# Narrow down-projection for the last three expert slot tiles, and a finer-grained hand-over of the last tile's second hidden half between PE, ACT and DVE

A Trainium2 kernel in raw Bass, reviewed for correctness before it was run.

## The reference

~~~python
import numpy as np
import jax
import jax.numpy as jnp
def _softmax(x, axis=-1):
    return jax.nn.softmax(x, axis=axis)
def _gelu(x):
    return jax.nn.gelu(x, approximate=True)
def _silu(x):
    return jax.nn.silu(x)
def _sigmoid(x):
    return jax.nn.sigmoid(x)
def _layernorm(x, axis=-1, eps=1e-05):
    m = jnp.mean(x, axis=axis, keepdims=True)
    v = jnp.var(x, axis=axis, keepdims=True)
    return (x - m) / jnp.sqrt(v + eps)
def _scatter_add(tgt, idx, src, axis=0):
    return tgt.at[idx].add(src)
def _segment_sum(src, seg, n):
    return jax.ops.segment_sum(src, seg, n)
kernel_name = 'mk_vit_tower_cls_d1_tok_img1024_r4_cda388'
def setup_inputs(seed: int=0):
    np.random.seed(seed)
    _w = jnp.asarray
    def _rec_inputs():
        import jax
        import jax.numpy as jnp
        _rk = jax.random.key(seed)
        x = -0.00016672 + 0.999947 * jax.random.normal(jax.random.fold_in(_rk, 1), (32, 3, 96, 96), jnp.float32)
        cls_tok = 0.02 * jax.random.normal(jax.random.fold_in(_rk, 5), (1, 1, 256), jnp.float32)
        return (x, cls_tok)
    x, cls_tok = _rec_inputs()
    def _L0_tok_setup():
        import jax, jax.numpy as jnp
        import numpy as np
        PATCH = 16
        key = jax.random.key(seed)
        k1, k2, k3 = jax.random.split(key, 3)
        B, C, H, Wd = (64, 3, 96, 96)
        patch_dim = C * PATCH * PATCH
        embed_dim = 256
        x = jax.random.normal(k1, (B, C, H, Wd), dtype=jnp.float32)
        W = jax.random.normal(k2, (embed_dim, patch_dim), dtype=jnp.float32) * patch_dim ** (-0.5)
        b = jax.random.normal(k3, (embed_dim,), dtype=jnp.float32) * 0.01
        return {'x': x, 'W': W, 'b': b}
    _L0_tok_all = _L0_tok_setup()
    _L0_tok_in = {k: v for k, v in _L0_tok_all.items() if k in ('W', 'b')}
    del _L0_tok_all
    def _L0_attn_setup():
        import jax, jax.numpy as jnp
        import numpy as np
        B, S, D, H = (4, 512, 256, 4)
        HD = D // H
        def _reference_tuple_inner(hidden_states, Wq, Wk, Wv, Wo, bo, betas, mem, z):
            b, s, d = hidden_states.shape
            h = betas.shape[1]
            hd = d // h
            def split(x):
                return x.reshape(b, s, h, hd).transpose(0, 2, 1, 3)
            q = split(hidden_states @ Wq.T)
            k = split(hidden_states @ Wk.T)
            v = split(hidden_states @ Wv.T)
            aw = jnp.einsum('bhqd,bhkd->bhqk', q, k)
            causal = jnp.tril(jnp.ones((s, s), bool))
            aw = jnp.where(causal, aw, jnp.finfo(aw.dtype).min)
            p = jax.nn.softmax(aw, axis=-1)
            attn = jnp.einsum('bhqk,bhkd->bhqd', p, v)
            sq = jax.nn.elu(q) + 1.0
            sk = jax.nn.elu(k) + 1.0
            A_mem = jnp.einsum('bhsd,hde->bhse', sq, mem) / (jnp.einsum('bhsd,hdo->bhso', sq, z) + 1e-06)
            g = jax.nn.sigmoid(betas)
            out = g * A_mem + (1.0 - g) * attn
            delta = jnp.einsum('bhsd,hde->bhse', sk, mem) / (jnp.einsum('bhsd,hdo->bhso', sk, z) + 1e-06)
            mem_new = mem + jnp.einsum('bhsd,bhse->hde', sk, v - delta) / b
            z_new = z + jnp.mean(jnp.sum(sk, axis=2), axis=0)[:, :, None]
            out = out.transpose(0, 2, 1, 3).reshape(b, s, d)
            out = out @ Wo.T + bo
            return (out, mem_new, z_new)
        key = jax.random.key(seed)
        ks = jax.random.split(key, 6)
        s = 0.02
        return {'hidden_states': jax.random.normal(ks[0], (B, S, D), jnp.float32), 'Wq': jax.random.normal(ks[1], (D, D), jnp.float32) * s, 'Wk': jax.random.normal(ks[2], (D, D), jnp.float32) * s, 'Wv': jax.random.normal(ks[3], (D, D), jnp.float32) * s, 'Wo': jax.random.normal(ks[4], (D, D), jnp.float32) * s, 'bo': jnp.zeros((D,), jnp.float32), 'betas': jax.random.normal(ks[5], (1, H, 1, 1), jnp.float32), 'mem': jnp.zeros((H, HD, HD), jnp.float32), 'z': jnp.zeros((H, HD, 1), jnp.float32)}
    _L0_attn_all = _L0_attn_setup()
    _L0_attn_in = {k: v for k, v in _L0_attn_all.items() if k in ('Wq', 'Wk', 'Wv', 'Wo', 'bo', 'betas', 'mem', 'z')}
    del _L0_attn_all
    def _L0_ffn_setup():
        import jax, jax.numpy as jnp
        import numpy as np
        D_MODEL = 256
        N_EXPERTS = 8
        TOP_K = 2
        HIDDEN = 4 * D_MODEL
        key = jax.random.key(seed)
        ks = jax.random.split(key, 6)
        B, S = (2, 512)
        x = jax.random.normal(ks[0], (B, S, D_MODEL), dtype=jnp.float32)
        shared_w1 = jax.random.normal(ks[1], (HIDDEN, D_MODEL), dtype=jnp.float32) * 0.02
        shared_w2 = jax.random.normal(ks[2], (D_MODEL, HIDDEN), dtype=jnp.float32) * 0.02
        experts_w1 = jax.random.normal(ks[3], (N_EXPERTS, HIDDEN, D_MODEL), dtype=jnp.float32) * 0.02
        experts_w2 = jax.random.normal(ks[4], (N_EXPERTS, D_MODEL, HIDDEN), dtype=jnp.float32) * 0.02
        gate_w = jax.random.normal(ks[5], (N_EXPERTS, D_MODEL), dtype=jnp.float32) * 0.02
        return {'x': x, 'shared_w1': shared_w1, 'shared_w2': shared_w2, 'experts_w1': experts_w1, 'experts_w2': experts_w2, 'gate_w': gate_w}
    _L0_ffn_all = _L0_ffn_setup()
    _L0_ffn_in = {k: v for k, v in _L0_ffn_all.items() if k in ('shared_w1', 'shared_w2', 'experts_w1', 'experts_w2', 'gate_w')}
    del _L0_ffn_all
    return {'x': x, 'cls_tok': cls_tok, 'L0_tok_W': _L0_tok_in['W'], 'L0_tok_b': _L0_tok_in['b'], 'L0_attn_Wq': _L0_attn_in['Wq'], 'L0_attn_Wk': _L0_attn_in['Wk'], 'L0_attn_Wv': _L0_attn_in['Wv'], 'L0_attn_Wo': _L0_attn_in['Wo'], 'L0_attn_bo': _L0_attn_in['bo'], 'L0_attn_betas': _L0_attn_in['betas'], 'L0_attn_mem': _L0_attn_in['mem'], 'L0_attn_z': _L0_attn_in['z'], 'L0_ffn_shared_w1': _L0_ffn_in['shared_w1'], 'L0_ffn_shared_w2': _L0_ffn_in['shared_w2'], 'L0_ffn_experts_w1': _L0_ffn_in['experts_w1'], 'L0_ffn_experts_w2': _L0_ffn_in['experts_w2'], 'L0_ffn_gate_w': _L0_ffn_in['gate_w']}
def reference(x, cls_tok, L0_tok_W, L0_tok_b, L0_attn_Wq, L0_attn_Wk, L0_attn_Wv, L0_attn_Wo, L0_attn_bo, L0_attn_betas, L0_attn_mem, L0_attn_z, L0_ffn_shared_w1, L0_ffn_shared_w2, L0_ffn_experts_w1, L0_ffn_experts_w2, L0_ffn_gate_w):
    import jax
    import jax.numpy as jnp
    def _L0_tok_ref(x, W, b):
        import jax, jax.numpy as jnp
        import numpy as np
        PATCH = 16
        B, C, H, Wd = x.shape
        ph = pw = PATCH
        gh, gw = (H // ph, Wd // pw)
        patches = x.reshape(B, C, gh, ph, gw, pw)
        patches = patches.transpose(0, 2, 4, 1, 3, 5).reshape(B, gh * gw, C * ph * pw)
        out = jnp.einsum('bnp,dp->bnd', patches, W) + b
        return out
    def _L0_attn_ref(hidden_states, Wq, Wk, Wv, Wo, bo, betas, mem, z):
        import jax, jax.numpy as jnp
        import numpy as np
        B, S, D, H = (4, 512, 256, 4)
        HD = D // H
        def _reference_tuple_inner(hidden_states, Wq, Wk, Wv, Wo, bo, betas, mem, z):
            b, s, d = hidden_states.shape
            h = betas.shape[1]
            hd = d // h
            def split(x):
                return x.reshape(b, s, h, hd).transpose(0, 2, 1, 3)
            q = split(hidden_states @ Wq.T)
            k = split(hidden_states @ Wk.T)
            v = split(hidden_states @ Wv.T)
            aw = jnp.einsum('bhqd,bhkd->bhqk', q, k)
            causal = jnp.tril(jnp.ones((s, s), bool))
            aw = jnp.where(causal, aw, jnp.finfo(aw.dtype).min)
            p = jax.nn.softmax(aw, axis=-1)
            attn = jnp.einsum('bhqk,bhkd->bhqd', p, v)
            sq = jax.nn.elu(q) + 1.0
            sk = jax.nn.elu(k) + 1.0
            A_mem = jnp.einsum('bhsd,hde->bhse', sq, mem) / (jnp.einsum('bhsd,hdo->bhso', sq, z) + 1e-06)
            g = jax.nn.sigmoid(betas)
            out = g * A_mem + (1.0 - g) * attn
            delta = jnp.einsum('bhsd,hde->bhse', sk, mem) / (jnp.einsum('bhsd,hdo->bhso', sk, z) + 1e-06)
            mem_new = mem + jnp.einsum('bhsd,bhse->hde', sk, v - delta) / b
            z_new = z + jnp.mean(jnp.sum(sk, axis=2), axis=0)[:, :, None]
            out = out.transpose(0, 2, 1, 3).reshape(b, s, d)
            out = out @ Wo.T + bo
            return (out, mem_new, z_new)
        return _reference_tuple_inner(hidden_states, Wq, Wk, Wv, Wo, bo, betas, mem, z)[0]
    def _L0_ffn_ref(x, shared_w1, shared_w2, experts_w1, experts_w2, gate_w):
        import jax, jax.numpy as jnp
        import numpy as np
        D_MODEL = 256
        N_EXPERTS = 8
        TOP_K = 2
        HIDDEN = 4 * D_MODEL
        B, S, D = x.shape
        T = B * S
        x_flat = x.reshape(T, D)
        shared = jnp.einsum('td,dh->th', x_flat, shared_w1.T)
        shared = jnp.einsum('th,hd->td', jax.nn.silu(shared), shared_w2.T)
        gate_logits = x_flat @ gate_w.T
        top_k_gates, top_k_idx = jax.lax.top_k(gate_logits, TOP_K)
        top_k_gates = jax.nn.softmax(top_k_gates, axis=1)
        gates = jnp.zeros((T, N_EXPERTS), dtype=x.dtype)
        gates = gates.at[jnp.arange(T)[:, None], top_k_idx].set(top_k_gates)
        h = jnp.einsum('td,ehd->teh', x_flat, experts_w1)
        expert_out = jnp.einsum('teh,edh->ted', jax.nn.silu(h), experts_w2)
        selected = jnp.einsum('ted,te->td', expert_out, gates)
        return (shared + selected).reshape(B, S, D)
    h = _L0_tok_ref(x, L0_tok_W, L0_tok_b)
    h = jnp.concatenate([jnp.broadcast_to(cls_tok, (h.shape[0], 1, h.shape[2])), h], axis=1)
    h = h + _L0_attn_ref(_layernorm(h, axis=-1), L0_attn_Wq, L0_attn_Wk, L0_attn_Wv, L0_attn_Wo, L0_attn_bo, L0_attn_betas, L0_attn_mem, L0_attn_z)
    h = h + _L0_ffn_ref(_layernorm(h, axis=-1), L0_ffn_shared_w1, L0_ffn_shared_w2, L0_ffn_experts_w1, L0_ffn_experts_w2, L0_ffn_gate_w)
    return h
_drawn_inputs = setup_inputs
def setup_inputs(seed=0):
    import zlib
    import numpy as np
    out = dict(_drawn_inputs(seed))
    spreads = {'L0_attn_bo': (0.0, 2.0), 'L0_attn_mem': (0.0, 0.1), 'L0_attn_z': (0.0, 0.1)}
    factors = {'cls_tok': 60.097,
     'L0_attn_Wk': 64.0,
     'L0_attn_Wv': 64.0,
     'L0_ffn_shared_w1': 8.0,
     'L0_ffn_shared_w2': 8.0,
     'L0_ffn_experts_w1': 23.279,
     'L0_ffn_experts_w2': 8.0,
     'L0_ffn_gate_w': 22.898}
    for name, (base, spread) in spreads.items():
        noise = np.random.default_rng([zlib.crc32(name.encode()), seed]).standard_normal(out[name].shape)
        drawn = base * np.exp(spread * noise) if base else spread * noise
        out[name] = jnp.asarray(drawn.astype(out[name].dtype))
    for name, factor in factors.items():
        out[name] = (out[name] * factor).astype(out[name].dtype)
    return out
~~~

## The kernel before

This version passed the check below.

Parts that the change does not touch are left out, as marked.

~~~python
from contextlib import ExitStack
import concourse.bass as bass
from concourse import mybir
ALU = mybir.AluOpType
ACT = mybir.ActivationFunctionType
F32 = mybir.dt.float32
F16 = mybir.dt.float16
U32 = mybir.dt.uint32
I32 = mybir.dt.int32
AX_X = mybir.AxisListType.X
P = 128
IMAGES, SEQ, D = 32, 37, 256
PER_TILE = 3
T = PER_TILE * SEQ
NT = -(-IMAGES // PER_TILE)
TOKENS = IMAGES * SEQ
LAST = TOKENS - (NT - 1) * T
HEADS, HD = 4, 64
KC = D // P
PATCH = 768
PC = PATCH // P
EXPERTS, HIDDEN = 8, 1024
HC = HIDDEN // P
SLOT_TILES = (2 * TOKENS + EXPERTS * (P - 1)) // P
EPS = 1e-5
ROUND = 1.5 * 2.0 ** 23
X_SCALE, W_SCALE, H_SCALE, G_SCALE = 64.0, 64.0, 16.0, 2.0 ** 14
CHUNK = 1024
CHUNKS = 4
UP_CHUNKS = 2
ACT_HI = 8
EW = CHUNKS * 2 * CHUNK
STAGES = 6
EARLY = 4
EMBED_PARTS = 3
WARM = 37
RING = 7
PATCH_RING = 3
ROWS = 4
POOL_ROWS = 5
DVE_XLN = (0, 1, 2, NT - 2)
PRODUCTS = ((0, 0, 0), (0, 0, 1), (0, 1, 0), (0, 1, 1), (1, 0, 0), (1, 0, 1))
UNITS = 10
UNIT = -(-TOKENS // UNITS)
def build(nc, patches, w_embed, embed_bias, w_qk, w_v, w_o, out_bias, betas, mem_z, w_ffn, w_gate,
          ident, ident16, causal, before, valid, token_id, dummy_id, lower, iota, steps, out):
    x_rows = nc.dram_tensor("x_rows", [NT * T, 2 * D], F16, kind="Internal").ap()
    with ExitStack() as ctx:
        def sb(name, shape, dt=F32):
            return ctx.enter_context(nc.sbuf_tensor(name, shape, dt))
        def sem(name):
            return ctx.enter_context(nc.semaphore(name))
        bank = [ctx.enter_context(nc.psum_tensor(f"bank{i}", [P, 512], F32)) for i in range(8)]
# ... lines 54 to 102 left out
        PATCH_CHUNK = EARLY * CHUNKS + used[0] // CHUNK
# ... lines 104 to 216 left out
        beta_exp = sem("beta_exp")
        mem_scaled = sem("mem_scaled")
        gate_hi = sem("gate_hi")
        gate_pair_ready = sem("gate_pair_ready")
        ones_ready = sem("ones_ready")
        dve_step = sem("dve_step")
        members_ready = sem("members_ready")
        ranks_ready = sem("ranks_ready")
        tile_values_ready = sem("tile_values_ready")
        tables_ready = sem("tables_ready")
        inverse_ready = sem("inverse_ready")
        slots_known = sem("slots_known")
        experts_known = sem("experts_known")
        proj_hi = sem("proj_hi")
        proj_lo = sem("proj_lo")
        w_hi = sem("w_hi")
        w_lo = sem("w_lo")
        slot_rows_in = [sem(f"slot_rows_in{i}") for i in range(4)]
        x_turned = sem("x_turned")
        x_t_ready = sem("x_t_ready")
        hid_ready = sem("hid_ready")
        hid_acted = sem("hid_acted")
        hi_ready = sem("hi_ready")
        lo_ready = sem("lo_ready")
        y_ready = sem("y_ready")
        y_half = sem("y_half")
        y_scaled = sem("y_scaled")
        shared_out = [sem(f"shared_out{i}") for i in range(3)]
        added = sem("added")
        def staged(eng, c):
            eng.wait_ge(stage_in[c % STAGES], 16 * (c // STAGES + 1))
        NCHUNK = (EXPERTS + 1) * CHUNKS
        STEPS = NT + 5
        STEP_CHUNKS = [0, 0, 0, 1, 1, 1, 1, 1, 1, 1, 1, 1]
        STEP_CHUNKS += [0] * (STEPS - len(STEP_CHUNKS))
        FRONT_CHUNKS = sum(STEP_CHUNKS)
        DRAIN_CHUNKS = 4
        assert FRONT_CHUNKS + DRAIN_CHUNKS <= EARLY * CHUNKS
        def chunks_at(step):
            if not 0 <= step < STEPS:
                return range(0)
            first = sum(STEP_CHUNKS[:step])
            return range(first, first + STEP_CHUNKS[step])
        LATE_SHARED = [0, 0, 0, 0, 1, 1, 1, 2, 2, 2]
        LATE_SLOT = [2, 2, 2, 2, 2, 2, 2]
        LATE_COUNTS = LATE_SHARED + LATE_SLOT
        assert FRONT_CHUNKS + DRAIN_CHUNKS + sum(LATE_COUNTS) == NCHUNK
        def late_at(n):
            if n >= len(LATE_COUNTS):
# ... lines 266 to 281 left out
        def embed_bank(t):
            if t == 1:
                return bank[1][0:T, D:2 * D]
            return bank[3 if t == 2 else 4][0:T, 0:D]
        def y_place(j):
            return 2 if j == SLOT_TILES - 1 else j % 2
        block = ctx.enter_context(nc.Block())
        def rows_bank(t):
            return bank[3] if t < NT - 3 else bank[0]
        def logits_in(t):
            at = bank[1] if t <= NT - 7 else bank[6]
            return at[0:T, D:D + 2 * EXPERTS]
        def up_bank(n, half_):
            return 1 + 4 * half_ if n < UNITS else 2 * (n % 2) + half_
        def down_bank(n):
# ... lines 297 to 304 left out
        def _(sp):
# ... lines 306 to 318 left out
            for part_ in range(EMBED_PARTS):
                each = PC // EMBED_PARTS
                sp.dma_start(s_we[:, part_ * each:(part_ + 1) * each].rearrange("p a b -> p (a b)"),
                             w_embed[:, part_ * each * D:(part_ + 1) * each * D]
                             ).then_inc(embed_in[part_], 16)
            sp.dma_start(s_eb[0:T], embed_bias).then_inc(bias_in, 16)
            load_patches(1)
# ... lines 326 to 331 left out
            for dst, src in ((s_causal[0:T], causal), (s_id, ident), (s_beta, betas),
                             (s_mem_z.rearrange("p a b -> p (a b)"), mem_z),
                             (s_wo.rearrange("p a b -> p (a b)"), w_o),
                             (s_wg.rearrange("p a b -> p (a b)"), w_gate)):
                sp.dma_start(dst, src).then_inc(attn_in, 16)
            load_patches(4)
            for dst, src in ((s_before[0:T], before), (s_valid[0:T], valid), (s_tid[0:T], token_id),
                             (s_dummy[:], dummy_id), (s_lower[0:T], lower), (s_iota[:], iota),
                             (s_steps[0:T], steps)):
                sp.dma_start(dst, src).then_inc(route_in, 16)
            sp.wait_ge(dummy_zero, 1)
            sp.dma_start(out[TOKENS:TOKENS + P], y[:, 2]).then_inc(dummy_out, 16)
# ... lines 344 to 361 left out
        def _(pe):
# ... lines 363 to 482 left out
            def logits(t):
# ... lines 484 to 499 left out
                mm.then_inc(logits_ready, 1)
            def turn(src):
                for q in range(4):
                    mm = nc.tensor.transpose(bank[4][:].bitcast(F16)[:, q * P:(q + 1) * P],
# ... lines 504 to 528 left out
            def shared_down(n, half_):
                pe.wait_ge(lo_ready, 2 * n + half_ + 1)
                if half_ == 0:
                    if n == 0:
# ... lines 533 to 589 left out
            turn_xln(s)
            mix_values(s - 3)
            def ranks():
                pe.wait_ge(members_ready, 1)
                pe.wait_ge(attn_ready, NT)
                pe.wait_ge(route_in, 7 * 16)
                pe.wait_ge(ones_ready, 1)
                flat = bank[7][0:T, 0:(NT + 1) * 8]
                nc.tensor.matmul(flat, s_before[0:T, :], member[0:T].rearrange("p a b -> p (a b)"),
                                 start=True, stop=False)
                for t in range(NT):
                    later = flat[:, (t + 1) * 8:].rearrange("p (a b) -> p a b", b=8)
                    src = member[0:T, t:t + 1, :].broadcast_to([T, NT - t, 8])
                    mm = nc.tensor.matmul(later, ones[0:T, :], src, start=False, stop=(t == NT - 1))
                mm.then_inc(ranks_ready, 1)
            def inverse():
                pe.wait_ge(tables_ready, 1)
                pe.wait_ge(tile_values_ready, 1)
                for a in range(2 * NT):
                    mm = nc.tensor.matmul(bank[7][:, 0:5 * SLOT_TILES], in_row[0:T, a],
                                          in_tile[0:T, a].rearrange("p c b -> p (c b)"),
                                          start=(a == 0), stop=(a == 2 * NT - 1))
                mm.then_inc(inverse_ready, 1)
            def narrow_chunk(n, b, base, c):
                if c % 4 == 0:
                    pe.wait_ge(lo_ready, 2 * n + c // 4 + 1)
                at = base + 2 * KC * CHUNK + c * 2 * D
                for hid, w in ((hid_hi, 0), (hid_hi, 1), (hid_lo, 0)):
                    mm = nc.tensor.matmul(bank[5 + b][:, 0:D], hid[:, b, c * P:(c + 1) * P],
                                          weights[:, bass.ds(at + w * D, D)],
                                          start=(c == 0 and hid is hid_hi and w == 0),
                                          stop=(c == HC - 1 and hid is hid_lo))
                if c == HC - 1:
                    mm.then_inc(y_ready, 1)
            turn_prob(NT - 4)
            turn_rows(NT - 7)
            project_qk(NT - 2)
            logits(NT - 7)
            turn_attn(NT - 5)
            scores(NT - 3)
            project_v(NT - 2)
            project_out(NT - 5)
            turn_xln(NT - 1)
            mix_values(NT - 4)
            turn_rows(NT - 6)
            turn_prob(NT - 3)
            logits(NT - 6)
            project_qk(NT - 1)
            turn_attn(NT - 4)
# ... lines 639 to 678 left out
                if n == 8:
                    inverse()
                shared_up(n, 0)
                if n == 4:
                    ranks()
                shared_up(n, 1)
            base_of = {}
            def know(j):
                base_of[j] = nc.values_load_multi_w_load_instructions(
                    expert_of[0:1, j:j + 1], engines=[mybir.EngineType.PE], min_val=EW, max_val=EXPERTS * EW,
                    skip_runtime_bounds_check_because="an expert's number is clamped to 1..EXPERTS where "
                                                      "expert_of is written")[1][0]
            def rows_of(j):
                pe.wait_ge(slot_rows_in[j % 4], 16 * (j // 4 + 1))
                if j == 0:
                    pe.wait_ge(h2_ready, NT)
                turn(slot_rows[:, j % 4])
            shared_down(UNITS - 2, 0)
            rows_of(0)
            shared_down(UNITS - 2, 1)
            pe.wait_ge(experts_known, 1)
            know(0)
            know(1)
            def up_chunk(n, b, m, base, c):
                o = bank[2 * b + c // 4][:, c % 4 * P:c % 4 * P + m]
                col = c * P
                for k in range(KC):
                    for w, x in ((0, 0), (0, 1), (1, 0)):
                        mm = nc.tensor.matmul(
                            o, weights[:, bass.ds(base + 2 * k * CHUNK + 2 * (col - col % D)
                                                  + w * D + col % D, P)],
                            x_t[:, b, (2 * x + k) * P:(2 * x + k) * P + m],
                            start=(k == 0 and w + x == 0), stop=(k == 1 and w == 1))
                if c % 4 == 3:
                    mm.then_inc(hid_ready, 1)
            def down_chunk(n, b, m, base, c):
                if c % 4 == 0:
                    pe.wait_ge(lo_ready, 2 * n + c // 4 + 1)
                at = base + 2 * KC * CHUNK + c * 2 * D
                nc.tensor.matmul(bank[5 + b][0:m, :], hid_hi[:, b, c * P:c * P + m],
                                 weights[:, bass.ds(at, 2 * D)], start=(c == 0), stop=False)
                mm = nc.tensor.matmul(bank[5 + b][0:m, 0:D], hid_lo[:, b, c * P:c * P + m],
                                      weights[:, bass.ds(at, D)], start=False, stop=(c == HC - 1))
                if c == HC - 1:
                    mm.then_inc(y_ready, 1)
            def first_slot():
                wait_split(pe, CHUNKS + UP_CHUNKS)
                n = UNITS
                pe.wait_ge(x_t_ready, 1)
                for c in range(HC):
                    up_chunk(n, 0, P, base_of[0], c)
                    if c == 5:
                        rows_of(1)
                    if c % 4 == 0:
                        pe.wait_ge(lo_ready, 2 * (UNITS - 1) + c // 4 + 1)
                    if c == 0:
                        pe.wait_ge(y_scaled, UNITS - 2)
                    shared_chunk(UNITS - 1, c)
                pe.wait_ge(y_scaled, UNITS - 1)
            def slot_step(j):
                this_expert, last_expert = base_of[j], base_of[j - 1]
                if j < EXPERTS:
                    wait_split(pe, (j + 1) * CHUNKS + UP_CHUNKS)
                n, b = UNITS + j, j % 2
                pe.wait_ge(x_t_ready, j + 1)
                for c in range(HC):
                    up_chunk(n, b, P, this_expert, c)
                    if c == 4 and j + 1 < SLOT_TILES:
                        rows_of(j + 1)
                        know(j + 1)
                    if c == 0 and j <= EXPERTS:
                        wait_split(pe, (j + 1) * CHUNKS)
                    down_chunk(n - 1, 1 - b, P, last_expert, c)
            def last_slot(j):
                this_expert, last_expert = base_of[j], base_of[j - 1]
                n, b = UNITS + j, j % 2
                pe.wait_ge(x_t_ready, j + 1)
                for c in range(HC):
                    up_chunk(n, b, P, this_expert, c)
                    if c < HC // 2:
                        narrow_chunk(n - 1, 1 - b, last_expert, 2 * c)
                        narrow_chunk(n - 1, 1 - b, last_expert, 2 * c + 1)
            first_slot()
            for j in range(1, SLOT_TILES - 1):
                slot_step(j)
            last_slot(SLOT_TILES - 1)
            for c in range(HC):
                narrow_chunk(UNITS + SLOT_TILES - 1, (SLOT_TILES - 1) % 2, base_of[SLOT_TILES - 1], c)
        @block.scalar
        def _(act):
            def exps(t):
                act.wait_ge(max_ready, t + 1)
                if t >= 2:
                    act.wait_ge(prob_turned, t - 1)
                for hd in range(HEADS):
                    src = bank[7 * (hd % 2)][0:T, (hd // 2) * T:(hd // 2 + 1) * T]
                    top_ = 2 * (hd % 2) + hd // 2
                    last = nc.scalar.activation(prob[0:T, t % 2, hd * T:(hd + 1) * T], src, ACT.Exp,
                                                bias=neg_max[0:T, t % 2, top_:top_ + 1])
                last.then_inc(prob_ready, 1)
            def copy_xln_t(t):
                act.wait_ge(xln_turned, t + 1)
                if t >= 2:
                    act.wait_ge(v_ready, t - 1)
                nc.scalar.copy(xln_t[:, t % 2], bank[1][:].bitcast(F16)[:, 0:512].rearrange(
                    "p (a b) -> p a b", b=128)[:, :, 0:T]).then_inc(xln_t_ready, 1)
            def copy_prob_t(t):
                act.wait_ge(prob_turned, t + 1)
                if t >= 2:
                    act.wait_ge(mixed_ready, t - 1)
# ... lines 789 to 801 left out
            def copy_qk(t):
# ... lines 803 to 805 left out
                nc.scalar.mul(qk_t[:, t % 2].rearrange("p a b -> p (a b)"),
                              bank[5][:, 0:4 * T], 1.0 / (X_SCALE * W_SCALE)).then_inc(qk_copied, 1)
            def copy_v(t):
                act.wait_ge(v_ready, t + 1)
                if t >= 3:
                    act.wait_ge(mixed_ready, t - 2)
                nc.scalar.mul(v[0:T, t % 3, :, 0:HD],
                              bank[6][0:T, 0:D].rearrange("p (a b) -> p a b", b=HD),
                              1.0 / (X_SCALE * W_SCALE)).then_inc(v_copied, 1)
            def tanh_q(t):
                act.wait_ge(qk_copied, t + 1)
                if t >= 2:
                    act.wait_ge(sq_ready, t - 1)
                nc.scalar.activation(q_den[:, t % 2].rearrange("p a b -> p (a b)"),
                                     qk_t[:, t % 2, 0:2].rearrange("p a b -> p (a b)"),
                                     ACT.Tanh, scale=0.5).then_inc(q_tanh_ready, 1)
                act.wait_ge(q_tanh_ready, t + 1)
                nc.scalar.activation(q_den[:, t % 2].rearrange("p a b -> p (a b)"),
                                     q_den[:, t % 2].rearrange("p a b -> p (a b)"),
                                     ACT.Copy, scale=-0.5, bias=0.5).then_inc(q_den_ready, 1)
            def split_hi(c):
                staged(act, c)
                nc.scalar.mul(hi_of(c), staged_of(c), W_SCALE).then_inc(w_hi, 1)
            def norm1(t):
                act.wait_ge(rstd1, t + 1)
# ... lines 831 to 854 left out
            def tanh_gaps():
                act.wait_ge(gap_ready, 1)
                nc.scalar.activation(gate_gap[0:T, 1], gate_gap[0:T, 0],
                                     ACT.Tanh, scale=0.5 / (X_SCALE * W_SCALE)).then_inc(gap_tanh, 1)
            def silu_half(n, m, half_):
                act.wait_ge(hid_ready, 2 * n + half_ + 1)
                if n >= 1:
                    act.wait_ge(lo_ready, 2 * n + half_ - 1)
                d_ = act_out[:, half_].rearrange("p (a b) -> p a b", b=P)[:, :, 0:m]
                s_ = bank[up_bank(n, half_)][:].rearrange("p (a b) -> p a b", b=P)[:, :, 0:m]
                nc.scalar.activation(d_, s_, ACT.Silu,
                                     scale=1.0 / (X_SCALE * W_SCALE)).then_inc(hid_acted, 1)
            def hidden_hi(n, half_):
                m = tokens_of(n) if n < UNITS else P
                act.wait_ge(hid_acted, 2 * n + half_ + 1)
# ... lines 870 to 872 left out
                dst = hid_hi[:, n % 2, half_ * 512:half_ * 512 + 512].rearrange("p (a b) -> p a b", b=P)[:, :, 0:m]
                nc.scalar.mul(dst, src, H_SCALE).then_inc(hi_ready, 1)
            def shared_silu(n, half_):
                silu_half(n, tokens_of(n), half_)
            act.wait_ge(w_qk_in, 16)
            nc.scalar.mul(w_qk16[:, :, 0], qk_stage, W_SCALE).then_inc(proj_hi, 1)
            act.wait_ge(w_v_in, 16)
            nc.scalar.mul(w_v16[:, :, 0], v_stage, W_SCALE).then_inc(proj_hi, 1)
            for s in range(NT + 1):
                if s == 2:
                    act.wait_ge(attn_in, 6 * 16)
                    nc.scalar.activation(keep[:, HEADS:], s_beta, ACT.Exp,
                                         scale=-1.0).then_inc(beta_exp, 1)
                    nc.scalar.mul(gate_pair[:, :, 0], s_wg, W_SCALE).then_inc(gate_hi, 1)
                if 0 <= s - 3:
                    copy_prob_t(s - 3)
# ... lines 889 to 934 left out
            copy_x2_t(NT - 4)
            hidden_hi(0, 1)
            drain_hi(0)
            copy_attn_t(NT - 2)
# ... lines 939 to 941 left out
            copy_attn_t(NT - 1)
            hidden_hi(1, 0)
            shared_silu(1, 1)
            hidden_hi(1, 1)
            copy_x2_t(NT - 3)
            drain_hi(2)
# ... lines 948 to 950 left out
            copy_x2_t(NT - 2)
            hidden_hi(2, 0)
            shared_silu(2, 1)
            copy_x2_t(NT - 1)
            hidden_hi(2, 1)
            shared_silu(3, 0)
            hidden_hi(3, 0)
            shared_silu(3, 1)
            hidden_hi(3, 1)
            drain_hi(3)
            for n in range(4, UNITS):
                for half_ in range(2):
                    shared_silu(n, half_)
                    hidden_hi(n, half_)
                if n == 4:
                    tanh_gaps()
                if n == 5:
                    act.wait_ge(wo_ready, NT)
                    act.wait_ge(logits_ready, NT)
                    act.wait_ge(row_lo_ready, NT)
                    for q in range(4):
                        act.wait_ge(h2_stored[q], 16 * len(range(q, NT, 4)))
                if n < UNITS - 1:
                    late_hi(n)
            copy_x_t(0)
            late_hi(UNITS - 1)
            for j in range(SLOT_TILES - 1):
                silu_half(UNITS + j, P, 0)
                if j < ACT_HI:
                    hidden_hi(UNITS + j, 0)
                copy_x_t(j + 1)
                silu_half(UNITS + j, P, 1)
                if j < ACT_HI:
                    hidden_hi(UNITS + j, 1)
                late_hi(UNITS + j)
            for half_ in range(2):
                silu_half(UNITS + SLOT_TILES - 1, P, half_)
                if half_ == 0:
                    hidden_hi(UNITS + SLOT_TILES - 1, 0)
        @block.gpsimd
        def _(pool):
            steps_done = [0]
            def link(ins):
                steps_done[0] += 1
                ins.then_inc(pool_step, 1)
                pool.wait_ge(pool_step, steps_done[0])
            def inv_std(t, src, done, slot):
                pool.wait_ge(src, t + 1)
                v_, y_ = var_eps[0:T, slot:slot + 1], newton[0:T, 0, slot:slot + 1]
                t_, a_ = newton[0:T, 1, slot:slot + 1], newton[0:T, 2, slot:slot + 1]
                link(nc.gpsimd.tensor_scalar_add(v_, mv[0:T, slot, 1:2], EPS))
                link(nc.gpsimd.tensor_tensor(y_, v_, half[0:T, 0:1], ALU.pow))
                link(nc.gpsimd.tensor_scalar(t_, y_, y_, v_, ALU.mult, ALU.mult))
                link(nc.gpsimd.tensor_scalar(a_, t_, -3.0, y_, ALU.add, ALU.mult))
                nc.gpsimd.tensor_scalar(rstd[0:T, slot:slot + 1], a_, -0.5 * X_SCALE, None, ALU.mult)
                nc.gpsimd.tensor_scalar(shift[0:T, slot:slot + 1], a_, mv[0:T, slot, 0:1], 0.5 * X_SCALE,
                                        ALU.mult, ALU.mult).then_inc(done, 1)
            def inv_std_pair(t1, t2):
                pool.wait_ge(stats1, t1 + 1)
                pool.wait_ge(stats2, t2 + 1)
                at = slice(2 * (t1 % 2), 2 * (t1 % 2) + 2)
                v_, y_, z_, n_ = var_eps[0:T, at], newton[0:T, 0, at], newton[0:T, 1, at], newton[0:T, 2, at]
                link(nc.gpsimd.tensor_scalar_add(v_, mv[0:T, at, 1], EPS))
                link(nc.gpsimd.tensor_tensor(y_, v_, half[0:T], ALU.pow))
                link(nc.gpsimd.tensor_tensor(z_, y_, y_, ALU.mult))
                link(nc.gpsimd.tensor_tensor(z_, z_, v_, ALU.mult))
                link(nc.gpsimd.tensor_scalar(z_, z_, 0.5 * X_SCALE, -1.5 * X_SCALE, ALU.mult, ALU.add))
                link(nc.gpsimd.tensor_tensor(n_, z_, y_, ALU.mult))
                nc.gpsimd.tensor_tensor(shift[0:T, at], n_, mv[0:T, at, 0], ALU.mult).then_inc(rstd1, 1)
                nc.gpsimd.tensor_scalar(rstd[0:T, at], n_, -1.0, None, ALU.mult).then_inc(rstd2, 1)
            def last_root(t):
                slot = 2 * (t % 2) + 1
# ... lines 1023 to 1032 left out
            def xln_lo(t):
                pool.wait_ge(xln_ready, t + 1)
                pool.wait_ge(xln_lo_ready, t)
                nc.gpsimd.tensor_tensor(xln_pair[0:T, t % 2, D:], xln[0:T, t % 2], xln_pair[0:T, t % 2, 0:D],
                                        ALU.subtract).then_inc(xln_lo_ready, 1)
            def row_lo(t):
                pool.wait_ge(row_hi_ready, t + 1)
                nc.gpsimd.tensor_tensor(rows[0:T, t % ROWS, D:2 * D], xln2[0:T, t % 2],
                                        rows[0:T, t % ROWS, 0:D], ALU.subtract).then_inc(row_lo_ready, 1)
            nc.gpsimd.memset(ones[:], 1.0).then_inc(ones_ready, 1)
            link(nc.gpsimd.memset(half[:], -0.5))
# ... lines 1044 to 1093 left out
            for j in range(SLOT_TILES):
# ... lines 1095 to 1099 left out
                nc.gpsimd.indirect_dma_start(
                    out=out, out_offset=bass.IndirectOffsetOnAxis(ap=add_id[:, j:j + 1], axis=0),
                    in_=y[:, y_place(j)], in_offset=None, compute_op=ALU.add).then_inc(added, 16)
        @block.vector
        def _(dve):
# ... lines 1105 to 1109 left out
            def max_score(t):
# ... lines 1111 to 1116 left out
                last.then_inc(max_ready, 1)
            def layer_stats(src, slot, done):
                link(nc.vector.bn_stats(stats[0:T, slot % 2], src))
                nc.vector.bn_aggr(mv[0:T, slot], stats[0:T, slot % 2]).then_inc(done, 1)
# ... lines 1121 to 1163 left out
            def residual(t):
# ... lines 1165 to 1172 left out
                layer_stats(h2[0:T, t % 4], 2 * (t % 2) + 1, stats2)
            def proj_lo_of(n, dst, src):
                dve.wait_ge(proj_hi, n + 1)
                nc.vector.scalar_tensor_tensor(out=dst[:, :, 1], in0=src, scalar=W_SCALE, in1=dst[:, :, 0],
                                               op0=ALU.mult, op1=ALU.subtract).then_inc(proj_lo, 1)
            def xln_lo(t):
                dve.wait_ge(xln_ready, t + 1)
                dve.wait_ge(xln_lo_ready, t)
                nc.vector.tensor_tensor(xln_pair[0:T, t % 2, D:], xln[0:T, t % 2], xln_pair[0:T, t % 2, 0:D],
                                        ALU.subtract).then_inc(xln_lo_ready, 1)
            def last_inv_std(t):
                slot = 2 * (t % 2) + 1
# ... lines 1185 to 1192 left out
            def row_lo(t):
# ... lines 1194 to 1196 left out
                nc.vector.tensor_tensor(rows[0:T, t % ROWS, D:2 * D], xln2[0:T, t % 2],
                                        rows[0:T, t % ROWS, 0:D],
                                        ALU.subtract).then_inc(row_lo_ready, 1)
            logit = sb("logit", [P, 8])
            def top2(t):
# ... lines 1202 to 1207 left out
            def gaps():
                dve.wait_ge(top_done, NT)
                nc.vector.tensor_tensor(gate_gap[0:T, 0].rearrange("p (a b) -> p a b", b=1),
                                        top[0:T, :, 1:2], top[0:T, :, 0:1],
                                        ALU.subtract).then_inc(gap_ready, 1)
            def split_hidden(n, b, m, half_):
                dve.wait_ge(hid_acted, 2 * n + half_ + 1)
                if n >= 2 and half_ == 0:
# ... lines 1216 to 1220 left out
                if n >= UNITS + ACT_HI and (n < UNITS + SLOT_TILES - 1 or half_):
                    nc.vector.tensor_scalar(four(hid_hi), src, H_SCALE, None, ALU.mult).then_inc(hi_ready, 1)
                dve.wait_ge(hi_ready, 2 * n + half_ + 1)
                nc.vector.scalar_tensor_tensor(out=four(hid_lo), in0=src, scalar=H_SCALE,
                                               in1=four(hid_hi), op0=ALU.mult,
                                               op1=ALU.subtract).then_inc(lo_ready, 1)
            def split_lo(c):
                dve.wait_ge(w_hi, c + 1)
                nc.vector.scalar_tensor_tensor(out=lo_of(c), in0=staged_of(c), scalar=W_SCALE,
                                               in1=hi_of(c), op0=ALU.mult,
                                               op1=ALU.subtract).then_inc(w_lo, 1)
            dve.wait_ge(bias_in, 16)
            for s in range(NT + 1):
# ... lines 1234 to 1261 left out
                if s == 2:
# ... lines 1263 to 1281 left out
                    nc.vector.scalar_tensor_tensor(out=gate_pair[:, :, 1], in0=s_wg, scalar=W_SCALE,
                                                   in1=gate_pair[:, :, 0], op0=ALU.mult,
                                                   op1=ALU.subtract).then_inc(gate_pair_ready, 1)
                if 0 <= s - 3 and s < NT - 1:
                    combine(s - 3)
# ... lines 1287 to 1385 left out
            def slot_tables():
# ... lines 1387 to 1396 left out
                link(nc.vector.tensor_scalar(slot_gate[:], gate_sum[:],
                                             1.0 / (G_SCALE * H_SCALE * W_SCALE), None, ALU.mult))
            def output(n, b, m, dst, scale):
                dve.wait_ge(y_ready, n + 1)
                nc.vector.tensor_scalar(dst, bank[5 + b][0:m, 0:D], scale, None,
                                        ALU.mult).then_inc(y_half, 1)
                dve.wait_ge(y_half, n - UNITS + 1)
                nc.vector.scalar_tensor_tensor(out=dst, in0=bank[5 + b][0:m, D:2 * D], scalar=scale,
                                               in1=dst, op0=ALU.mult, op1=ALU.add).then_inc(y_scaled, 1)
            def last_y(j):
                n = UNITS + j
                dve.wait_ge(y_ready, n + 1)
                nc.vector.tensor_scalar(y[:, y_place(j)], bank[5 + j % 2][:, 0:D], slot_gate[:, j:j + 1], None,
                                        ALU.mult).then_inc(y_scaled, 1)
            def shared_y(n):
# ... lines 1412 to 1415 left out
                nc.vector.tensor_scalar(y[0:m, n % 3], bank[down_bank(n)][0:m, 0:D],
                                        1.0 / (H_SCALE * W_SCALE), None, ALU.mult).then_inc(y_scaled, 1)
            def drain_lo(n):
                split_lo(FRONT_CHUNKS + n)
# ... lines 1420 to 1476 left out
            fill_rows(1)
            late_lo(5)
            shared_lo(7, 0)
            shared_lo(7, 1)
            shared_y(6)
            late_lo(6)
            slot_tables()
            shared_lo(8, 0)
            shared_lo(8, 1)
            shared_y(7)
            late_lo(7)
            shared_lo(9, 0)
            shared_lo(9, 1)
            shared_y(8)
            late_lo(8)
            late_lo(9)
            def slot_y(j):
                output(UNITS + j, j % 2, P, y[:, j % 2], slot_gate[:, j:j + 1])
            for j in range(SLOT_TILES - 1):
                split_hidden(UNITS + j, j % 2, P, 0)
                if j == 0:
                    shared_y(UNITS - 1)
                elif j >= ACT_HI:
                    dve.wait_ge(added, 16 * (j - 2))
                    slot_y(j - 1)
                split_hidden(UNITS + j, j % 2, P, 1)
                if j == 1:
                    late_lo(UNITS + j)
                    for q in range(3):
                        dve.wait_ge(shared_out[q], 16 * len(range(q, UNITS, 3)))
                if 1 <= j < ACT_HI:
                    if j >= 3:
                        dve.wait_ge(added, 16 * (j - 2))
                    slot_y(j - 1)
                if j != 1:
                    late_lo(UNITS + j)
            j = SLOT_TILES - 1
            dve.wait_ge(added, 16 * (j - 2))
            last_y(j - 1)
            split_hidden(UNITS + j, j % 2, P, 0)
            split_hidden(UNITS + j, j % 2, P, 1)
            last_y(SLOT_TILES - 1)
def kernel(x, cls_tok, L0_tok_W, L0_tok_b, L0_attn_Wq, L0_attn_Wk, L0_attn_Wv, L0_attn_Wo, L0_attn_bo,
           L0_attn_betas, L0_attn_mem, L0_attn_z, L0_ffn_shared_w1, L0_ffn_shared_w2,
           L0_ffn_experts_w1, L0_ffn_experts_w2, L0_ffn_gate_w):
    import ml_dtypes
    import numpy as np
    import concourse.bacc as bacc
    from concourse.bass_utils import run_bass_kernel_spmd
    f32 = np.float32
    def fold(w):
        k, n = w.shape
        return w.reshape(k // P, P, n).transpose(1, 0, 2).reshape(P, -1)
    px = np.asarray(x).reshape(IMAGES, 3, 6, 16, 6, 16).transpose(0, 2, 4, 1, 3, 5).reshape(IMAGES, 36, PATCH)
    padded = np.zeros((NT * PER_TILE, SEQ, PATCH), f32)
    padded[:IMAGES, 1:] = px
    patches = padded.reshape(NT, T, PC, P).transpose(0, 3, 2, 1).reshape(NT, P, PC * T)
    eb = np.concatenate([np.asarray(cls_tok).reshape(1, D), np.broadcast_to(L0_tok_b, (SEQ - 1, D))])
    embed_bias = np.concatenate([eb] * PER_TILE)
    wq, wk = np.asarray(L0_attn_Wq).T, np.asarray(L0_attn_Wk).T
    turned = np.arange(D).reshape(HEADS, HD)[:, ::-1].reshape(-1)
    w_qk = np.concatenate([wq[:, turned], wk[:, turned]], axis=1)
    mem = np.zeros((P, KC, P), f32)
    z = np.zeros((P, KC, 2), f32)
    for hd in range(HEADS):
        at = slice(HD * (hd % 2), HD * (hd % 2) + HD)
        mem[at, hd // 2, at] = np.asarray(L0_attn_mem)[hd, ::-1]
        z[at, hd // 2, hd % 2] = np.asarray(L0_attn_z)[hd, ::-1, 0]
    w1 = np.concatenate([np.asarray(L0_ffn_shared_w1)[None], np.asarray(L0_ffn_experts_w1)])
    w2 = np.concatenate([np.asarray(L0_ffn_shared_w2)[None], np.asarray(L0_ffn_experts_w2)])
    n = EXPERTS + 1
    w1 = w1.transpose(0, 2, 1).reshape(n, KC, P, HIDDEN).transpose(0, 2, 1, 3).reshape(n, P, KC * HIDDEN)
    w2 = w2.transpose(0, 2, 1).reshape(n, HC, P, D).transpose(0, 2, 1, 3).reshape(n, P, HC * D)
    tok = np.arange(T)
    same = tok[:, None] // SEQ == tok[None, :] // SEQ
    causal = np.where(same & (tok[None, :] <= tok[:, None]), 0.0, -1e30)
    causal = np.concatenate([causal, causal], axis=1).astype(ml_dtypes.bfloat16)
    dummy_id = (TOKENS + np.arange(P, dtype=f32))[:, None]
    token_id = (np.arange(NT)[None, :] * T + tok[:, None]).astype(f32)
    valid = (token_id < TOKENS).astype(f32)
    steps = (P * np.arange(10)).astype(f32)
# ... lines 1558 to 1572 left out
    for name, a in ins.items():
        a = np.ascontiguousarray(a)
        arrays[f"in_{name}"] = a
        args[name] = nc.dram_tensor(f"in_{name}", a.shape, mybir.dt.from_np(a.dtype), kind="ExternalInput").ap()
    out = nc.dram_tensor("out_rows", (TOKENS + P, D), F32, kind="ExternalOutput").ap()
# ... lines 1578 to 1581 left out
~~~

## The change

The change shortens the tail of the expert phase. Slot tile 23 now also uses the narrow down-projection, which sums all three products into 256 columns so that one scaled copy finishes it. The down-projection in the last two slot steps starts one chunk later, behind the up-projection. The last tile's second hidden half is cut into two 256-column parts with semaphores of their own, the second part going to a spare PSUM bank, so SiLU, split and down-projection can follow each other sooner.

~~~diff
--- before.py
+++ after.py
@@ -237,8 +237,12 @@
         hid_ready = sem("hid_ready")
         hid_acted = sem("hid_acted")
         hi_ready = sem("hi_ready")
         lo_ready = sem("lo_ready")
+        last_up = sem("last_up")
+        last_acted = sem("last_acted")
+        last_hi = sem("last_hi")
+        last_lo = sem("last_lo")
         y_ready = sem("y_ready")
         y_half = sem("y_half")
         y_scaled = sem("y_scaled")
         shared_out = [sem(f"shared_out{i}") for i in range(3)]
@@ -610,9 +614,12 @@
                                           in_tile[0:T, a].rearrange("p c b -> p (c b)"),
                                           start=(a == 0), stop=(a == 2 * NT - 1))
                 mm.then_inc(inverse_ready, 1)
             def narrow_chunk(n, b, base, c):
-                if c % 4 == 0:
+                if n == UNITS + SLOT_TILES - 1 and c >= 4:
+                    if c % 2 == 0:
+                        pe.wait_ge(last_lo, c // 2 - 1)
+                elif c % 4 == 0:
                     pe.wait_ge(lo_ready, 2 * n + c // 4 + 1)
                 at = base + 2 * KC * CHUNK + c * 2 * D
                 for hid, w in ((hid_hi, 0), (hid_hi, 1), (hid_lo, 0)):
                     mm = nc.tensor.matmul(bank[5 + b][:, 0:D], hid[:, b, c * P:(c + 1) * P],
@@ -699,18 +706,22 @@
             pe.wait_ge(experts_known, 1)
             know(0)
             know(1)
             def up_chunk(n, b, m, base, c):
-                o = bank[2 * b + c // 4][:, c % 4 * P:c % 4 * P + m]
+                to = bank[4] if n == UNITS + SLOT_TILES - 1 and c >= 6 else bank[2 * b + c // 4]
+                o = to[:, c % 4 * P:c % 4 * P + m]
                 col = c * P
                 for k in range(KC):
                     for w, x in ((0, 0), (0, 1), (1, 0)):
                         mm = nc.tensor.matmul(
                             o, weights[:, bass.ds(base + 2 * k * CHUNK + 2 * (col - col % D)
                                                   + w * D + col % D, P)],
                             x_t[:, b, (2 * x + k) * P:(2 * x + k) * P + m],
                             start=(k == 0 and w + x == 0), stop=(k == 1 and w == 1))
-                if c % 4 == 3:
+                if n == UNITS + SLOT_TILES - 1 and c >= 4:
+                    if c % 2 == 1:
+                        mm.then_inc(last_up, 1)
+                elif c % 4 == 3:
                     mm.then_inc(hid_ready, 1)
             def down_chunk(n, b, m, base, c):
                 if c % 4 == 0:
                     pe.wait_ge(lo_ready, 2 * n + c // 4 + 1)
@@ -748,21 +759,25 @@
                         know(j + 1)
                     if c == 0 and j <= EXPERTS:
                         wait_split(pe, (j + 1) * CHUNKS)
                     down_chunk(n - 1, 1 - b, P, last_expert, c)
-            def last_slot(j):
+            def late_slot(j):
                 this_expert, last_expert = base_of[j], base_of[j - 1]
                 n, b = UNITS + j, j % 2
                 pe.wait_ge(x_t_ready, j + 1)
                 for c in range(HC):
                     up_chunk(n, b, P, this_expert, c)
-                    if c < HC // 2:
-                        narrow_chunk(n - 1, 1 - b, last_expert, 2 * c)
-                        narrow_chunk(n - 1, 1 - b, last_expert, 2 * c + 1)
+                    if 1 <= c <= HC // 2:
+                        narrow_chunk(n - 1, 1 - b, last_expert, 2 * c - 2)
+                        narrow_chunk(n - 1, 1 - b, last_expert, 2 * c - 1)
+                    if c == HC // 2 and j + 1 < SLOT_TILES:
+                        rows_of(j + 1)
+                        know(j + 1)
             first_slot()
-            for j in range(1, SLOT_TILES - 1):
+            for j in range(1, SLOT_TILES - 2):
                 slot_step(j)
-            last_slot(SLOT_TILES - 1)
+            late_slot(SLOT_TILES - 2)
+            late_slot(SLOT_TILES - 1)
             for c in range(HC):
                 narrow_chunk(UNITS + SLOT_TILES - 1, (SLOT_TILES - 1) % 2, base_of[SLOT_TILES - 1], c)
         @block.scalar
         def _(act):
@@ -982,12 +997,19 @@
                 silu_half(UNITS + j, P, 1)
                 if j < ACT_HI:
                     hidden_hi(UNITS + j, 1)
                 late_hi(UNITS + j)
-            for half_ in range(2):
-                silu_half(UNITS + SLOT_TILES - 1, P, half_)
-                if half_ == 0:
-                    hidden_hi(UNITS + SLOT_TILES - 1, 0)
+            def last_silu(part_):
+                n = UNITS + SLOT_TILES - 1
+                act.wait_ge(last_up, part_ + 1)
+                at = slice(part_ * 2 * P, part_ * 2 * P + 2 * P)
+                nc.scalar.activation(act_out[:, 1, at], bank[4 if part_ else up_bank(n, 1)][:, at], ACT.Silu,
+                                     scale=1.0 / (X_SCALE * W_SCALE)).then_inc(last_acted, 1)
+            silu_half(UNITS + SLOT_TILES - 1, P, 0)
+            act.wait_ge(lo_ready, 2 * (UNITS + SLOT_TILES - 1))
+            hidden_hi(UNITS + SLOT_TILES - 1, 0)
+            last_silu(0)
+            last_silu(1)
         @block.gpsimd
         def _(pool):
             steps_done = [0]
             def link(ins):
@@ -1497,9 +1519,12 @@
                 if j == 0:
                     shared_y(UNITS - 1)
                 elif j >= ACT_HI:
                     dve.wait_ge(added, 16 * (j - 2))
-                    slot_y(j - 1)
+                    if j == SLOT_TILES - 2:
+                        last_y(j - 1)
+                    else:
+                        slot_y(j - 1)
                 split_hidden(UNITS + j, j % 2, P, 1)
                 if j == 1:
                     late_lo(UNITS + j)
                     for q in range(3):
@@ -1513,9 +1538,17 @@
             j = SLOT_TILES - 1
             dve.wait_ge(added, 16 * (j - 2))
             last_y(j - 1)
             split_hidden(UNITS + j, j % 2, P, 0)
-            split_hidden(UNITS + j, j % 2, P, 1)
+            for part_ in range(2):
+                at = slice(512 + part_ * 2 * P, 512 + part_ * 2 * P + 2 * P)
+                src = act_out[:, 1, part_ * 2 * P:part_ * 2 * P + 2 * P]
+                dve.wait_ge(last_acted, part_ + 1)
+                nc.vector.tensor_scalar(hid_hi[:, j % 2, at], src, H_SCALE, None, ALU.mult).then_inc(last_hi, 1)
+                dve.wait_ge(last_hi, part_ + 1)
+                nc.vector.scalar_tensor_tensor(out=hid_lo[:, j % 2, at], in0=src, scalar=H_SCALE,
+                                               in1=hid_hi[:, j % 2, at], op0=ALU.mult,
+                                               op1=ALU.subtract).then_inc(last_lo, 1)
             last_y(SLOT_TILES - 1)
 def kernel(x, cls_tok, L0_tok_W, L0_tok_b, L0_attn_Wq, L0_attn_Wk, L0_attn_Wv, L0_attn_Wo, L0_attn_bo,
            L0_attn_betas, L0_attn_mem, L0_attn_z, L0_ffn_shared_w1, L0_ffn_shared_w2,
            L0_ffn_experts_w1, L0_ffn_experts_w2, L0_ffn_gate_w):
~~~

## The check

The check is the build for the chip, then a run in the instruction-level simulator with its race detector on. The run must end, and the outputs must be finite and agree with the reference within bounds. The ways it can end:

A. it passes
B. a data race: two accesses to the same memory (SBUF, PSUM or DRAM) that nothing orders, a PSUM bank conflict among them
C. a semaphore race: a wait that different increments can meet, or an increment or clear that is not ordered with a wait and can change what the wait sees
D. deadlock or hang: instructions wait on each other for ever, whether the build finds the cycle, the simulator stops, or the run times out
E. NaN or inf turns up in an output or on the way
F. wrong values: finite, but they differ from the reference by more than the check allows
G. a read of memory that was never written or still holds another tile's data, or an access out of bounds
H. the build refuses the kernel: no space, an operand or instruction that the hardware rules do not allow, or a check of the builder such as low-precision accumulation
I. the chip stops the program with an error

## The review, before the run

Real numbers: `SLOT_TILES` = 3384 // 128 = 26 and `UNITS` = 10. The last slot is j = 25, n = 35, b = 1. `slot_step` now covers j = 1..23, and `late_slot` covers 24 and 25.

**Bank 4 reuse (riskiest).** `up_chunk` sends chunks 6 and 7 of n = 35 to `bank[4]`, columns 256..511. Bank 4 also receives the transposes of `turn`. The last is `rows_of(25)` in `late_slot(24)`, read by ACT's `copy_x_t(25)`. `late_slot(25)` opens with `pe.wait_ge(x_t_ready, j + 1)` = 26, so that read is over. `turn` for 25 follows the wait for 25, so `copy_x_t(24)` is over too. `last_silu(1)` reads `bank[4][:, 256:512]` after `last_up` 2, set by chunk 7. `last_silu(0)` reads bank 3 columns 0..255 after `last_up` 1, set by chunk 5. From then on PE writes only banks 4 and 6, so there is no collision.

**Down banks.**
- `narrow_chunk(33)` writes bank 6 after `lo_ready` 67. DVE's `slot_y(21)` read it before `lo_ready` 66.
- `narrow_chunk(34)` writes bank 5 after 69. `slot_y(22)` read it between 67 and 68.
- `narrow_chunk(35)` writes bank 6 after 71. `last_y(23)` read it between 69 and 70.

**Form of the product.** Slots 23, 24 and 25 are computed by `narrow_chunk` and drained by `last_y`. The DVE test `j == SLOT_TILES - 2` selects `last_y(23)`, so producer and consumer agree. `y_half` stops at 23 and nothing waits for more. `y_scaled` still rises once per slot. `y_place(23)` is 1, the same buffer as before.

**Moved narrow chunks.** For c = 1..4 the pairs 2c-2 and 2c-1 give 0..7 exactly once. The move has a side effect: `hid_ready` 71 (chunk 3) now comes before `narrow_chunk(34, 4)`, so it no longer implies `lo_ready` 70. ACT's `hidden_hi(35, 0)` increments `hi_ready`, as DVE does for (34, 1), so this could have become a semaphore race. The added `act.wait_ge(lo_ready, 2 * (UNITS + SLOT_TILES - 1))` = 70 closes it. DVE reaches 70 only after its own wait on `hi_ready` 70.

**act_out half 1.** `last_silu` has no `lo_ready` wait of its own. The same wait for 70 precedes it and covers `split_hidden(34, 1)`, the last reader.

**hid_hi / hid_lo, b = 1, columns 512..1023.** The last readers are the matmuls of `narrow_chunk(33)`. DVE passes `last_y(24)`, which needs `y_ready` 35, before writing. The slices 512..767 and 768..1023 match chunks 4,5 and 6,7. PE waits `last_lo` ≥ `c // 2 - 1`, which is 1 at c = 4 and 2 at c = 6. The low part reads the high part only after `dve.wait_ge(last_hi, part_ + 1)`.

**Deadlock.**
- Slot 24: PE waits for `lo_ready` 67 and 68. These need `y_ready` 33, given by `slot_step(23)`, and `copy_x_t(24)`, whose transposes were issued there too.
- Slot 25: `x_t_ready` 26 needs chunk 3 and `rows_of(25)` of slot 24, both already issued. `lo_ready` 70 needs `y_ready` 34 and `hid_ready` 70, both from slot 24.
- DVE's `last_y(24)` needs `y_ready` 35 at c = 4 of slot 25, ahead of any need for `last_lo`.
- No cycle was found, and no wait for `lo_ready`, `hi_ready` or `hid_acted` 72 remains in the code shown.

**Other checks, safe.** `know(25)` runs once and before use. Banks 0..3 are protected through `x_t_ready`, as before. Each new semaphore is incremented by one engine only. Scales are unchanged, and so are `start` and `stop` in `narrow_chunk` and `up_chunk`.

**Least trust.** The ACT tail deserves it, where a single wait guards both `hi_ready` and `act_out`. A smaller doubt is the number of semaphores: four are added to a long list that is only partly shown, against the 256 on the core, of which some are reserved. The hidden lines of `hidden_hi` and `split_hidden` are unchanged. The orderings above for `hid_hi` also follow from `hid_ready` and `y_ready`.

Chances: A 0.90, B 0.03, C 0.02, D 0.02, E 0.003, F 0.012, G 0.005, H 0.01, I 0.00.

Forecast: A

## The result

The version passed the check. It also gave the right result on a Trainium2 chip.

## An earlier try

An earlier version of this change failed with a semaphore race:

~~~text
SemaphoreRace: Activation (I-11336) increments semaphore 198:hi_ready from 70 to 71 and is not ordered after DVE (I-13025)'s wait for it >= 70, which can be met by DVE (I-13023) (incremented it to 70) and also by this update: on hardware the wait may pass after either.
~~~

From that version to this one:

~~~diff
--- before.py
+++ after.py
@@ -701,19 +701,20 @@
                     pe.wait_ge(h2_ready, NT)
                 turn(slot_rows[:, j % 4])
             shared_down(UNITS - 2, 0)
             rows_of(0)
             shared_down(UNITS - 2, 1)
             pe.wait_ge(experts_known, 1)
             know(0)
             know(1)
             def up_chunk(n, b, m, base, c):
-                o = bank[2 * b + c // 4][:, c % 4 * P:c % 4 * P + m]
+                to = bank[4] if n == UNITS + SLOT_TILES - 1 and c >= 6 else bank[2 * b + c // 4]
+                o = to[:, c % 4 * P:c % 4 * P + m]
                 col = c * P
                 for k in range(KC):
                     for w, x in ((0, 0), (0, 1), (1, 0)):
                         mm = nc.tensor.matmul(
                             o, weights[:, bass.ds(base + 2 * k * CHUNK + 2 * (col - col % D)
                                                   + w * D + col % D, P)],
                             x_t[:, b, (2 * x + k) * P:(2 * x + k) * P + m],
                             start=(k == 0 and w + x == 0), stop=(k == 1 and w == 1))
                 if n == UNITS + SLOT_TILES - 1 and c >= 4:
@@ -994,24 +995,23 @@
                     hidden_hi(UNITS + j, 0)
                 copy_x_t(j + 1)
                 silu_half(UNITS + j, P, 1)
                 if j < ACT_HI:
                     hidden_hi(UNITS + j, 1)
                 late_hi(UNITS + j)
             def last_silu(part_):
                 n = UNITS + SLOT_TILES - 1
                 act.wait_ge(last_up, part_ + 1)
-                if part_ == 0:
-                    act.wait_ge(lo_ready, 2 * n)
                 at = slice(part_ * 2 * P, part_ * 2 * P + 2 * P)
-                nc.scalar.activation(act_out[:, 1, at], bank[up_bank(n, 1)][:, at], ACT.Silu,
+                nc.scalar.activation(act_out[:, 1, at], bank[4 if part_ else up_bank(n, 1)][:, at], ACT.Silu,
                                      scale=1.0 / (X_SCALE * W_SCALE)).then_inc(last_acted, 1)
             silu_half(UNITS + SLOT_TILES - 1, P, 0)
+            act.wait_ge(lo_ready, 2 * (UNITS + SLOT_TILES - 1))
             hidden_hi(UNITS + SLOT_TILES - 1, 0)
             last_silu(0)
             last_silu(1)
         @block.gpsimd
         def _(pool):
             steps_done = [0]
             def link(ins):
                 steps_done[0] += 1
                 ins.then_inc(pool_step, 1)
~~~

## Which parts matter

Each of these was run through the same check:

- the change without its part at lines 986 to 989 (from `for half_ in range(2):`) of the kernel before: failed with a semaphore race ("SemaphoreRace: Activation (I-11336) increments semaphore 198:hi_ready from 70 to 71 and is not ordered after DVE (I-13023)'s wait for it >= 70, which can be met by DVE (I-13021) (incremented it to 70) and also by this update: on hardware the wait may pass after either.")
- the change without its part at lines 1501 to 1517 (from `slot_y(j - 1)`) of the kernel before: deadlocked ("DeadlockException: Deadlock detected! / simulate(): machine quiescent with 8 timeline(s) still parked — deadlock: /   core 0 I-11923: parked on SemWait { wait: SyncWait { sync_type: semaphore, id: 206, ant_name: Some("y_scaled"), wait_mode: sem_ge_imm, wait_value: Some(36), wait_reg: None }, receive_overhead_ns: 8 }")

## Why

**`hi_ready`, the riskiest place.** `SLOT_TILES` is 26 and `UNITS` is 10, so the last slot has n = 35. For slots 8 to 24 the increments of `hi_ready` come from DVE. For (35, 0) the increment comes from ACT, because DVE's condition is `(n < UNITS + SLOT_TILES - 1 or half_)`. DVE takes the count to 70 for (34, 1) and then waits for 70. ACT's increment to 71 must not be able to meet that wait as well; in this kernel it is ordered after the wait.

In the kernel before, PE provided the order. `narrow_chunk(34, 4)` ran at c = 2 and waited for `lo_ready` 70, and chunk 3 raised `hid_ready` to 71 only afterwards. The change runs that narrow chunk at c = 3, behind the up-projection, so `hid_ready` 71 now comes first. The wait in `silu_half(35, 0)` is only `2 * n + half_ - 1` = 69, one short.

The new line `act.wait_ge(lo_ready, 2 * (UNITS + SLOT_TILES - 1))`, which is 70, restores the order. DVE raises `lo_ready` to 70 only after passing its wait on `hi_ready`.

Two runs decide this. The earlier try had the same wait inside `last_silu(0)`, after `hidden_hi`, and failed with "increments semaphore 198:hi_ready from 70 to 71 and is not ordered after DVE". The change with ACT's old tail, which lacks the wait, failed with the same race. That variant would also lack an increment for `hid_ready` 72, but the race was reported first.

**The new hand-over must change on all engines.** In the run that kept DVE's old lines, DVE's order is `last_y(24)`, `split_hidden(35, 0)`, `split_hidden(35, 1)`, `last_y(25)`. The third of these waits for `hid_acted` 72. ACT's order is `silu_half(35, 0)`, which brings `hid_acted` to 71, then `hidden_hi`, then two `last_silu` calls that raise only `last_acted`.

So DVE waits for an increment that ACT no longer makes. On PE, `narrow_chunk(35, 4)` waits for `last_lo` 1, which DVE would never give. The message shows a wait for `y_scaled` 36, which is 10 units plus 26 slots, so the last `last_y` is missing. The code of that waiter is not printed.

**Bank 4.** `up_bank(35, 1)` is 3. Chunks 4 and 5 go to bank 3 and chunks 6 and 7 to `bank[4]`, so PE does not write bank 3 while `last_silu(0)` reads it. The Trainium skill's PSUM page says that two engines in one bank and quadrant at the same time collide even at disjoint columns.

Bank 4 is free because slot 25 opens with `pe.wait_ge(x_t_ready, j + 1)` = 26, after ACT has copied the last transposes out; the code of `copy_x_t` is not printed. The earlier try kept both parts in bank 3, but its report names only the semaphore, so it does not show that the bank move is needed. That slip alone was not run.

**Slot 23's drain.** `late_slot(24)` fills only columns 0..255 of bank 6 for n = 33, and `if j == SLOT_TILES - 2` selects `last_y(23)` to match. With `slot_y(23)` DVE would also add columns 256..511, which `narrow_chunk` does not write, and the values would be wrong. The DVE run above contained this mismatch but stopped in a deadlock, so the effect on the values was not seen.

**Buffers.** `act_out` half 1 is covered by the same wait for 70, since `split_hidden(34, 1)` is its last reader. The upper half of `hid_hi` and `hid_lo`, b = 1, is written after `last_y(24)`, which needs `y_ready` 35, after all matmuls of n = 33. PE's waits `c // 2 - 1` are 1 and 2, matching two increments of `last_lo`.

## On a chip

The result states that the kernel was right on a Trainium2 chip, so the values are confirmed there for what was run. The PSUM page says that a bank collision can end with an error status and wrong data, and the number of chip runs is not shown, so the order in code remains the argument that holds for other timings. No gain in time is shown.

## The review in hindsight

The forecast was right. The deciding step was: "it no longer implies `lo_ready` 70. ACT's `hidden_hi(35, 0)` increments `hi_ready`, as DVE does for (34, 1), so this could have become a semaphore race." The review found that moving the narrow chunks removed an indirect order, and closed the suspicion with the added wait for 70. The earlier try and the run with ACT's old tail both fail with exactly this race, and both lack the wait at that point. Naming the ACT tail as the place of least trust fits that evidence.

The review could have added that `silu_half(35, 0)` already waits for `lo_ready` 69. That number shows why the existing wait is not enough. The earlier try shows that the new one must stand before `hidden_hi`, not merely somewhere in the tail.

The statement that no wait for `lo_ready`, `hi_ready` or `hid_acted` 72 remains in the code shown was the right deadlock check. The run with DVE's old lines puts the wait for `hid_acted` 72 back and hangs. The bank 4 argument holds by the code, but no run tests it alone.

## What to carry to other kernels

When work on one engine is moved later, list the waits it carried and ask which increments elsewhere were ordered only through them; here moving a narrow chunk past an increment of `hid_ready` lost the order on `hi_ready`. Where a semaphore's increments pass from one engine to another, the new engine's first increment must not be able to meet a wait for a count that the old engine's increments reach; ordering it after that wait does this, and the wait that ensures the order must stand before that increment. When part of a counted sequence moves to new semaphores, change every waiter on the counts that moved, because one left behind can wait for ever.
